# Reordering of the Vector engine's steady-state loop in the GLA phase (gate, layer norm, recurrence scan, output norm)

A Trainium2 kernel in raw Bass, reviewed for correctness before it was run.

## The reference

~~~python
import numpy as np
import jax
import jax.numpy as jnp
def _softmax(x, axis=-1):
    return jax.nn.softmax(x, axis=axis)
def _gelu(x):
    return jax.nn.gelu(x, approximate=True)
def _silu(x):
    return jax.nn.silu(x)
def _sigmoid(x):
    return jax.nn.sigmoid(x)
def _layernorm(x, axis=-1, eps=1e-05):
    m = jnp.mean(x, axis=axis, keepdims=True)
    v = jnp.var(x, axis=axis, keepdims=True)
    return (x - m) / jnp.sqrt(v + eps)
def _scatter_add(tgt, idx, src, axis=0):
    return tgt.at[idx].add(src)
def _segment_sum(src, seg, n):
    return jax.ops.segment_sum(src, seg, n)
kernel_name = 'mk_macaron_d2_jaxref_r8_7f5ae3'
def setup_inputs(seed: int=0):
    np.random.seed(seed)
    _w = jnp.asarray
    def _L0_attn_setup():
        import jax, jax.numpy as jnp
        import numpy as np
        B, T, DIM, H = (4, 128, 128, 16)
        D = DIM // H
        def _lin(x, Wt, bias):
            return x @ Wt.T + bias
        def _l2norm(x, eps=1e-12):
            n = jnp.sqrt(jnp.sum(x * x, axis=-1, keepdims=True))
            return x / jnp.maximum(n, eps)
        key = jax.random.key(seed)
        ks = jax.random.split(key, 18)
        W = lambda k: jax.random.normal(k, (DIM, DIM), jnp.float32) * 0.02
        b = lambda k: jax.random.normal(k, (DIM,), jnp.float32) * 0.02
        return {'x': jax.random.normal(ks[0], (B, T, DIM), jnp.float32), 'Wsq': W(ks[1]), 'bsq': b(ks[2]), 'Wsk': W(ks[3]), 'bsk': b(ks[4]), 'Wsv': W(ks[5]), 'bsv': b(ks[6]), 'Wg': jax.random.normal(ks[7], (H, DIM), jnp.float32) * 0.02, 'bg': jax.random.normal(ks[8], (H,), jnp.float32) * 0.02, 'Wq': W(ks[9]), 'bq': b(ks[10]), 'Wk': W(ks[11]), 'bk': b(ks[12]), 'Wv': W(ks[13]), 'bv': b(ks[14]), 'Wo': W(ks[15]), 'bo': b(ks[16]), 'temp': jnp.ones((1, H, 1, 1), jnp.float32)}
    _L0_attn_in = _L0_attn_setup()
    def _L0_ffn_setup():
        import jax, jax.numpy as jnp
        import numpy as np
        ALPHA = 1.0
        key = jax.random.key(seed)
        ks = jax.random.split(key, 7)
        B, S, IN, OUT = (8, 1024, 128, 128)
        RANK, DDIM, UDIM = (4, 100, 50)
        return {'hidden_states': jax.random.normal(ks[0], (B, S, IN), dtype=jnp.float32), 'W': jax.random.normal(ks[1], (OUT, IN), dtype=jnp.float32) * 0.02, 'b': jax.random.normal(ks[2], (OUT,), dtype=jnp.float32) * 0.02, 'lora_down': jax.random.normal(ks[3], (RANK, DDIM), dtype=jnp.float32) * 0.1, 'lora_up': jax.random.normal(ks[4], (UDIM, RANK), dtype=jnp.float32) * 0.1, 'down_aux': jax.random.normal(ks[5], (DDIM, IN), dtype=jnp.float32) * 0.03, 'up_aux': jax.random.normal(ks[6], (OUT, UDIM), dtype=jnp.float32) * 0.03}
    _L0_ffn_in = _L0_ffn_setup()
    def _L1_attn_setup():
        import jax, jax.numpy as jnp
        import numpy as np
        B, L, HID = (2, 256, 128)
        H = 16
        D = HID // H
        LR = 16
        EPS = 1e-05
        GLN = 16.0
        SCALE = D ** (-0.5)
        def _reference_tuple_inner(x, Wq, Wk, Wv, Wg1, Wg2, bg2, Wg, g_norm_w, Wo):
            Bb, Ll, Hid = x.shape
            q = (x @ Wq).reshape(Bb, Ll, H, D)
            k = (x @ Wk).reshape(Bb, Ll, H, D)
            v = (x @ Wv).reshape(Bb, Ll, H, D)
            gk = jax.nn.log_sigmoid(x @ Wg1 @ Wg2 + bg2).reshape(Bb, Ll, H, D) / GLN
            def step(S, inp):
                q_t, k_t, v_t, gk_t = inp
                S = jnp.exp(gk_t)[..., None] * S + k_t[..., None] * v_t[..., None, :]
                o_t = jnp.einsum('bhdv,bhd->bhv', S, q_t) * SCALE
                return (S, o_t)
            S0 = jnp.zeros((Bb, H, D, D), x.dtype)
            scan_in = tuple((jnp.moveaxis(t, 1, 0) for t in (q, k, v, gk)))
            S, o = jax.lax.scan(step, S0, scan_in)
            o = jnp.moveaxis(o, 0, 1)
            o = o * jax.lax.rsqrt(jnp.mean(o * o, axis=-1, keepdims=True) + EPS) * g_norm_w
            o = o.reshape(Bb, Ll, Hid)
            g = x @ Wg
            o = o * (g * jax.nn.sigmoid(g))
            o = o @ Wo
            return (o, S[:, None])
        key = jax.random.key(seed)
        ks = jax.random.split(key, 9)
        s = 0.02
        return {'x': jax.random.normal(ks[0], (B, L, HID), jnp.float32), 'Wq': jax.random.normal(ks[1], (HID, HID), jnp.float32) * s, 'Wk': jax.random.normal(ks[2], (HID, HID), jnp.float32) * s, 'Wv': jax.random.normal(ks[3], (HID, HID), jnp.float32) * s, 'Wg1': jax.random.normal(ks[4], (HID, LR), jnp.float32) * s, 'Wg2': jax.random.normal(ks[5], (LR, HID), jnp.float32) * s, 'bg2': jnp.zeros((HID,), jnp.float32), 'Wg': jax.random.normal(ks[6], (HID, HID), jnp.float32) * s, 'g_norm_w': jnp.ones((D,), jnp.float32), 'Wo': jax.random.normal(ks[7], (HID, HID), jnp.float32) * s}
    _L1_attn_in = _L1_attn_setup()
    def _L1_ffn_setup():
        import jax, jax.numpy as jnp
        import numpy as np
        B, N, DIM = (2, 256, 128)
        HEADS, DIM_HEAD, EXPERTS = (8, 64, 8)
        SCALE = DIM_HEAD ** (-0.5)
        key = jax.random.key(seed)
        ks = jax.random.split(key, 6)
        dim_inner = HEADS * DIM_HEAD
        return {'x': jax.random.normal(ks[0], (B, N, DIM), jnp.float32), 'w_q': jax.random.normal(ks[1], (DIM, dim_inner), jnp.float32) * 0.02, 'w_k': jax.random.normal(ks[2], (DIM, dim_inner), jnp.float32) * 0.02, 'w_gate': jax.random.normal(ks[3], (DIM, HEADS * EXPERTS), jnp.float32) * 0.02, 'value_experts': jax.random.normal(ks[4], (EXPERTS, HEADS, DIM, DIM_HEAD), jnp.float32) * 0.02, 'output_experts': jax.random.normal(ks[5], (EXPERTS, HEADS, DIM_HEAD, DIM), jnp.float32) * 0.02}
    _L1_ffn_in = _L1_ffn_setup()
    _d = {'L0_attn_x': _L0_attn_in['x'], 'L0_attn_Wsq': _L0_attn_in['Wsq'], 'L0_attn_bsq': _L0_attn_in['bsq'], 'L0_attn_Wsk': _L0_attn_in['Wsk'], 'L0_attn_bsk': _L0_attn_in['bsk'], 'L0_attn_Wsv': _L0_attn_in['Wsv'], 'L0_attn_bsv': _L0_attn_in['bsv'], 'L0_attn_Wg': _L0_attn_in['Wg'], 'L0_attn_bg': _L0_attn_in['bg'], 'L0_attn_Wq': _L0_attn_in['Wq'], 'L0_attn_bq': _L0_attn_in['bq'], 'L0_attn_Wk': _L0_attn_in['Wk'], 'L0_attn_bk': _L0_attn_in['bk'], 'L0_attn_Wv': _L0_attn_in['Wv'], 'L0_attn_bv': _L0_attn_in['bv'], 'L0_attn_Wo': _L0_attn_in['Wo'], 'L0_attn_bo': _L0_attn_in['bo'], 'L0_attn_temp': _L0_attn_in['temp'], 'L0_ffn_W': _L0_ffn_in['W'], 'L0_ffn_b': _L0_ffn_in['b'], 'L0_ffn_lora_down': _L0_ffn_in['lora_down'], 'L0_ffn_lora_up': _L0_ffn_in['lora_up'], 'L0_ffn_down_aux': _L0_ffn_in['down_aux'], 'L0_ffn_up_aux': _L0_ffn_in['up_aux'], 'L1_attn_Wq': _L1_attn_in['Wq'], 'L1_attn_Wk': _L1_attn_in['Wk'], 'L1_attn_Wv': _L1_attn_in['Wv'], 'L1_attn_Wg1': _L1_attn_in['Wg1'], 'L1_attn_Wg2': _L1_attn_in['Wg2'], 'L1_attn_bg2': _L1_attn_in['bg2'], 'L1_attn_Wg': _L1_attn_in['Wg'], 'L1_attn_g_norm_w': _L1_attn_in['g_norm_w'], 'L1_attn_Wo': _L1_attn_in['Wo'], 'L1_ffn_w_q': _L1_ffn_in['w_q'], 'L1_ffn_w_k': _L1_ffn_in['w_k'], 'L1_ffn_w_gate': _L1_ffn_in['w_gate'], 'L1_ffn_value_experts': _L1_ffn_in['value_experts'], 'L1_ffn_output_experts': _L1_ffn_in['output_experts']}
    _x0 = _d['L0_attn_x']
    _d['L0_attn_x'] = jax.random.normal(jax.random.fold_in(jax.random.key(seed), 1), (16, 256, 128), dtype=_x0.dtype)
    del _x0
    return _d
def reference(L0_attn_x, L0_attn_Wsq, L0_attn_bsq, L0_attn_Wsk, L0_attn_bsk, L0_attn_Wsv, L0_attn_bsv, L0_attn_Wg, L0_attn_bg, L0_attn_Wq, L0_attn_bq, L0_attn_Wk, L0_attn_bk, L0_attn_Wv, L0_attn_bv, L0_attn_Wo, L0_attn_bo, L0_attn_temp, L0_ffn_W, L0_ffn_b, L0_ffn_lora_down, L0_ffn_lora_up, L0_ffn_down_aux, L0_ffn_up_aux, L1_attn_Wq, L1_attn_Wk, L1_attn_Wv, L1_attn_Wg1, L1_attn_Wg2, L1_attn_bg2, L1_attn_Wg, L1_attn_g_norm_w, L1_attn_Wo, L1_ffn_w_q, L1_ffn_w_k, L1_ffn_w_gate, L1_ffn_value_experts, L1_ffn_output_experts):
    def _L0_attn_ref(x, Wsq, bsq, Wsk, bsk, Wsv, bsv, Wg, bg, Wq, bq, Wk, bk, Wv, bv, Wo, bo, temp):
        import jax, jax.numpy as jnp
        import numpy as np
        B, T, DIM, H = (4, 128, 128, 16)
        D = DIM // H
        def _lin(x, Wt, bias):
            return x @ Wt.T + bias
        def _l2norm(x, eps=1e-12):
            n = jnp.sqrt(jnp.sum(x * x, axis=-1, keepdims=True))
            return x / jnp.maximum(n, eps)
        Bx, Tx, C = x.shape
        nh, hd = (H, C // H)
        sq = _lin(x, Wsq, bsq).reshape(Bx, Tx, nh, hd)
        sk = _lin(x, Wsk, bsk).reshape(Bx, Tx, nh, hd)
        sv = _lin(x, Wsv, bsv).reshape(Bx, Tx, nh, hd)
        g = jnp.exp(-jax.nn.softplus(_lin(x, Wg, bg)))
        def step(M, inp):
            g_t, k_t, v_t, q_t = inp
            M = g_t[..., None, None] * M + k_t[..., None] * v_t[..., None, :]
            h = jnp.einsum('bhd,bhde->bhe', q_t, M)
            return (M, h)
        xs = (g.transpose(1, 0, 2), sk.transpose(1, 0, 2, 3), sv.transpose(1, 0, 2, 3), sq.transpose(1, 0, 2, 3))
        M0 = jnp.zeros((Bx, nh, hd, hd), x.dtype)
        _, hs = jax.lax.scan(step, M0, xs)
        Hseq = hs.transpose(1, 0, 2, 3).reshape(Bx, Tx, C)
        Q = _lin(Hseq, Wq, bq).reshape(Bx, Tx, nh, hd).transpose(0, 2, 1, 3)
        K = _lin(Hseq, Wk, bk).reshape(Bx, Tx, nh, hd).transpose(0, 2, 1, 3)
        V = _lin(x, Wv, bv).reshape(Bx, Tx, nh, hd).transpose(0, 2, 1, 3)
        Q = _l2norm(Q)
        K = _l2norm(K)
        scores = jnp.einsum('bhqd,bhkd->bhqk', Q, K) * jax.nn.softplus(temp)
        attn = jax.nn.softmax(scores, axis=-1)
        out = jnp.einsum('bhqk,bhkd->bhqd', attn, V).transpose(0, 2, 1, 3).reshape(Bx, Tx, C)
        return _lin(out, Wo, bo)
    def _L0_ffn_ref(hidden_states, W, b, lora_down, lora_up, down_aux, up_aux):
        import jax, jax.numpy as jnp
        import numpy as np
        ALPHA = 1.0
        lilora_weight = up_aux @ (lora_up @ (lora_down @ down_aux))
        base = jnp.einsum('bsi,oi->bso', hidden_states, W) + b
        delta = jnp.einsum('bsi,oi->bso', hidden_states, lilora_weight)
        return base + ALPHA * delta
    def _L1_attn_ref(x, Wq, Wk, Wv, Wg1, Wg2, bg2, Wg, g_norm_w, Wo):
        import jax, jax.numpy as jnp
        import numpy as np
        B, L, HID = (2, 256, 128)
        H = 16
        D = HID // H
        LR = 16
        EPS = 1e-05
        GLN = 16.0
        SCALE = D ** (-0.5)
        def _reference_tuple_inner(x, Wq, Wk, Wv, Wg1, Wg2, bg2, Wg, g_norm_w, Wo):
            Bb, Ll, Hid = x.shape
            q = (x @ Wq).reshape(Bb, Ll, H, D)
            k = (x @ Wk).reshape(Bb, Ll, H, D)
            v = (x @ Wv).reshape(Bb, Ll, H, D)
            gk = jax.nn.log_sigmoid(x @ Wg1 @ Wg2 + bg2).reshape(Bb, Ll, H, D) / GLN
            def step(S, inp):
                q_t, k_t, v_t, gk_t = inp
                S = jnp.exp(gk_t)[..., None] * S + k_t[..., None] * v_t[..., None, :]
                o_t = jnp.einsum('bhdv,bhd->bhv', S, q_t) * SCALE
                return (S, o_t)
            S0 = jnp.zeros((Bb, H, D, D), x.dtype)
            scan_in = tuple((jnp.moveaxis(t, 1, 0) for t in (q, k, v, gk)))
            S, o = jax.lax.scan(step, S0, scan_in)
            o = jnp.moveaxis(o, 0, 1)
            o = o * jax.lax.rsqrt(jnp.mean(o * o, axis=-1, keepdims=True) + EPS) * g_norm_w
            o = o.reshape(Bb, Ll, Hid)
            g = x @ Wg
            o = o * (g * jax.nn.sigmoid(g))
            o = o @ Wo
            return (o, S[:, None])
        return _reference_tuple_inner(x, Wq, Wk, Wv, Wg1, Wg2, bg2, Wg, g_norm_w, Wo)[0]
    def _L1_ffn_ref(x, w_q, w_k, w_gate, value_experts, output_experts):
        import jax, jax.numpy as jnp
        import numpy as np
        B, N, DIM = (2, 256, 128)
        HEADS, DIM_HEAD, EXPERTS = (8, 64, 8)
        SCALE = DIM_HEAD ** (-0.5)
        b, n, _ = x.shape
        q = (x @ w_q).reshape(b, n, HEADS, DIM_HEAD).transpose(0, 2, 1, 3)
        k = (x @ w_k).reshape(b, n, HEADS, DIM_HEAD).transpose(0, 2, 1, 3)
        gates = jax.nn.sigmoid((x @ w_gate).reshape(b, n, HEADS, EXPERTS).transpose(0, 2, 1, 3))
        sel = jnp.argmax(gates, axis=-1)
        gm = jax.nn.one_hot(sel, EXPERTS, dtype=x.dtype) * gates
        values = jnp.einsum('bhne,ehdk,bnd->bhnk', gm, value_experts, x)
        sim = jnp.einsum('bhid,bhjd->bhij', q * SCALE, k)
        causal_mask = jnp.triu(jnp.ones((n, n), dtype=bool), 1)
        sim = jnp.where(causal_mask, jnp.finfo(sim.dtype).min, sim)
        attn = jax.nn.softmax(sim, axis=-1)
        out = jnp.einsum('bhij,bhjk->bhik', attn, values)
        out = jnp.einsum('bhne,ehkd,bhnk->bhnd', gm, output_experts, out)
        return out.sum(axis=1)
    x = L0_attn_x
    x = x + 0.5 * _L0_ffn_ref(_layernorm(x, axis=-1), L0_ffn_W, L0_ffn_b, L0_ffn_lora_down, L0_ffn_lora_up, L0_ffn_down_aux, L0_ffn_up_aux)
    x = x + _L0_attn_ref(_layernorm(x, axis=-1), L0_attn_Wsq, L0_attn_bsq, L0_attn_Wsk, L0_attn_bsk, L0_attn_Wsv, L0_attn_bsv, L0_attn_Wg, L0_attn_bg, L0_attn_Wq, L0_attn_bq, L0_attn_Wk, L0_attn_bk, L0_attn_Wv, L0_attn_bv, L0_attn_Wo, L0_attn_bo, L0_attn_temp)
    x = x + 0.5 * _L0_ffn_ref(_layernorm(x, axis=-1), L0_ffn_W, L0_ffn_b, L0_ffn_lora_down, L0_ffn_lora_up, L0_ffn_down_aux, L0_ffn_up_aux)
    x = x + 0.5 * _L1_ffn_ref(_layernorm(x, axis=-1), L1_ffn_w_q, L1_ffn_w_k, L1_ffn_w_gate, L1_ffn_value_experts, L1_ffn_output_experts)
    x = x + _L1_attn_ref(_layernorm(x, axis=-1), L1_attn_Wq, L1_attn_Wk, L1_attn_Wv, L1_attn_Wg1, L1_attn_Wg2, L1_attn_bg2, L1_attn_Wg, L1_attn_g_norm_w, L1_attn_Wo)
    x = x + 0.5 * _L1_ffn_ref(_layernorm(x, axis=-1), L1_ffn_w_q, L1_ffn_w_k, L1_ffn_w_gate, L1_ffn_value_experts, L1_ffn_output_experts)
    return x
_drawn_inputs = setup_inputs
def setup_inputs(seed=0):
    import zlib
    import numpy as np
    out = dict(_drawn_inputs(seed))
    spreads = {'L0_attn_temp': (1.0, 0.6), 'L1_attn_bg2': (0.0, 2.0), 'L1_attn_g_norm_w': (1.0, 0.6)}
    factors = {'L0_attn_Wsq': 8.0,
     'L0_attn_bsq': 8.0,
     'L0_attn_Wsk': 8.0,
     'L0_attn_bsk': 8.0,
     'L0_attn_Wsv': 8.0,
     'L0_attn_bsv': 8.0,
     'L0_attn_Wg': 8.0,
     'L0_attn_bg': 8.0,
     'L0_attn_Wq': 8.0,
     'L0_attn_bq': 8.0,
     'L0_attn_Wk': 8.0,
     'L0_attn_bk': 36.109,
     'L0_attn_Wv': 8.0,
     'L0_attn_bv': 8.0,
     'L0_attn_Wo': 8.0,
     'L0_attn_bo': 2.771,
     'L0_ffn_b': 2.936,
     'L0_ffn_lora_down': 3.921,
     'L0_ffn_lora_up': 4.35,
     'L0_ffn_down_aux': 3.687,
     'L0_ffn_up_aux': 4.036,
     'L1_attn_Wg1': 27.886,
     'L1_attn_Wg2': 25.097,
     'L1_ffn_w_q': 8.0,
     'L1_ffn_w_k': 8.0,
     'L1_ffn_w_gate': 8.0,
     'L1_ffn_value_experts': 8.0,
     'L1_ffn_output_experts': 8.0}
    for name, (base, spread) in spreads.items():
        noise = np.random.default_rng([zlib.crc32(name.encode()), seed]).standard_normal(out[name].shape)
        drawn = base * np.exp(spread * noise) if base else spread * noise
        out[name] = jnp.asarray(drawn.astype(out[name].dtype))
    for name, factor in factors.items():
        out[name] = (out[name] * factor).astype(out[name].dtype)
    return out
~~~

## The kernel before

This version passed the check below.

Parts that the change does not touch are left out, as marked.

~~~python
from contextlib import ExitStack
import numpy as np
import concourse.bass as bass
from concourse import mybir
ALU = mybir.AluOpType
ACT = mybir.ActivationFunctionType
F32 = mybir.dt.float32
F32R = mybir.dt.float32r
BF16 = mybir.dt.bfloat16
U32 = mybir.dt.uint32
AX_X = mybir.AxisListType.X
P = 128
B, T, C = 16, 256, 128
TILES = T // P
LN_EPS = 1e-5
H, D = 16, 8
GLA_RANK = 16
GLA_NORM = 16.0
RMS_EPS = 1e-5
L2_FLOOR = 1e-24
ROOT_SCALE = 2.0 ** 18
LANES = P // 32
GROUPS = H // LANES
SPLIT = 4
EXP_SAFE = 80.0
EH, EK, NE = 8, 64, 8
PAIRS = EH // 2
BLOCKS = 3
MASKED = -1e30
FFN_TILES = 4
AHEAD = 4
LOG_EXP_SET = "natural_log_exp_and_others"
# ... lines 33 to 53 left out
def ln_stats(dve, chain, s, x_tiles, tiles):
# ... lines 55 to 59 left out
    chain.link(ins)
    dve.tensor_scalar(s.var_eps[:, 0:tiles], s.mean_var[:, 0:tiles, 1], LN_EPS, None,
                      ALU.add).then_inc(s.var_ready, 1)
def ln_apply(dve, s, x_tiles, tiles, n):
# ... lines 64 to 94 left out
class Ctx:
    def __init__(self, nc, k, phase, kind=None):
        self.nc, self.k, self.phase, self.kind, self.stack = nc, k, phase, kind or phase, ExitStack()
    def __enter__(self):
# ... lines 99 to 102 left out
    def sb(self, name, shape, dt=F32):
        return self.stack.enter_context(self.nc.sbuf_tensor(f"{self.phase}_{name}", shape, dt))
    def sem(self, name):
        kept = self.k.sems.setdefault(self.kind, {})
        if name not in kept:
            kept[name] = self.k.stack.enter_context(self.nc.semaphore(f"{self.kind}_{name}"))
# ... lines 109 to 114 left out
EARLY_WEIGHTS = ("ffn_WT", "ffn_b", "lora_downT", "down_aux", "lora_upT", "up_auxT", "bqk", "bv", "gnorm", "temp",
                 "gla_bg", "ident")
def phase_load(nc, k, dram):
    with Ctx(nc, k, "load") as c, nc.Block() as block:
# ... lines 119 to 166 left out
        def _(dve):
# ... lines 168 to 178 left out
            chain.link(dve.tensor_tensor(k.w_ffn[:], k.bank[2][:, 0:C], w["ffn_WT"][:], ALU.add))
            dve.tensor_scalar(k.w_ffn[:], k.w_ffn[:], 0.5, None, ALU.mult)
            for t in range(FFN_TILES):
                dve.tensor_scalar(k.b_ffn[:, t, :], k.bank[7][:, 0:C], 0.5, None, ALU.mult)
            dve.tensor_scalar(k.minus_bg[:], w["gla_bg"][:], -1.0, None, ALU.mult)
            dve.wait_ge(act_step, 4)
            chain.link(dve.tensor_tensor(t3[:], t2[:], t1[:], ALU.add))
            dve.tensor_scalar(k.exp_shift[:], t3[:], EXP_SAFE, 0.0, ALU.subtract, ALU.max)
            for t in range(TILES):
                dve.memset(k.l2_scale[:, 1, t, :], ROOT_SCALE ** 0.5)
                ins = dve.tensor_scalar(k.l2_scale[:, 0, t, :], t3[:], ROOT_SCALE ** 0.5, None, ALU.mult)
            chain.link(ins)
            chain.link(dve.tensor_scalar(k.exp_shift[:], k.exp_shift[:], -1.0, None, ALU.mult))
        @block.scalar
        def _(act):
# ... lines 194 to 199 left out
            act.activation(t2[:], t2[:], ACT.Ln, bias=1.0).then_inc(act_step, 1)
def phase_ffn(nc, k, name, late=None, split=None, kind="ffn"):
    steps = B * TILES // FFN_TILES
    with Ctx(nc, k, name, kind) as c, nc.Block() as block:
# ... lines 204 to 271 left out
        def _(act):
# ... lines 273 to 278 left out
            with act.Fori(0, steps) as i:
                norm_copy(i + 1)
                if split:
                    act.activation(part(split[1], i), part(split[0], i), ACT.Copy).then_inc(high_made, 1)
def outer_and_scan(dve, s, v_banks, v_bias, n):
    dve.wait_ge(s.qkT_ready, of(n))
    dve.wait_ge(s.prod_ready, before(n, 2, 2))
    for chunk in range(D // 2):
        dve.wait_ge(s.v_ready, of(n, chunk + 1, D // 2))
        for e in (2 * chunk, 2 * chunk + 1):
            v = v_banks[chunk % 2][:, (e % 2) * T:(e % 2 + 1) * T]
            if v_bias is None:
                ins = dve.tensor_tensor(s.kv[:, e, :], v, s.kT[:], ALU.mult)
            else:
# ... lines 293 to 300 left out
def query_states(pool, s, n):
    half = D // 2
    pool.wait_ge(s.sum_ready, before(n))
    for j in range(2):
        pool.wait_ge(s.scan_done, of(n, half * (j + 1), D))
        e = slice(half * j, half * (j + 1))
        pool.tensor_tensor(s.prod[:, e, :], s.M[:, e, :], s.qT[:].unsqueeze(1).broadcast_to([P, half, T]),
                           ALU.mult).then_inc(s.prod_ready, 1)
def spread_values(pe, s, v_banks, w_v, n, chunk):
    if chunk >= 2:
        pe.wait_ge(s.kv_done, of(n, 2 * (chunk - 1), D))
    for e in (2 * chunk, 2 * chunk + 1):
        ins = pe.matmul(v_banks[chunk % 2][:, (e % 2) * T:(e % 2 + 1) * T], w_v[:, e, :], s.nT[:],
                        start=True, stop=True)
    ins.then_inc(s.v_ready, 1)
# ... lines 316 to 336 left out
def phase_mixer(nc, k, name, kind="mixer"):
    w = k.w
    with Ctx(nc, k, name, kind) as c, nc.Block() as block:
# ... lines 340 to 369 left out
        k_banks = [k.bank[2], k.bank[5]]
        score_bank, o_bank, misc, proj, v_banks = k.bank[0:3], k.bank[3], k.bank[4], k.bank[5], k.bank[6:8]
        sum_bank = [o_bank, misc]
        o_rows = [v_banks[t][:, :].rearrange("p (h e) -> p h e", h=H) for t in range(TILES)]
        @block.tensor
        def _(pe):
# ... lines 376 to 379 left out
            def project(n):
# ... lines 381 to 391 left out
                for chunk in range(2):
                    spread_values(pe, s, v_banks, w["mix_v"], n, chunk)
            def spread_rest(n, chunk):
                spread_values(pe, s, v_banks, w["mix_v"], n, chunk)
            def sum_states(n, half):
                pe.wait_ge(s.prod_ready, of(n, half + 1, 2))
                if half == 0:
                    pe.wait_ge(s.kv_done, of(n, D, D))
                for e in range(half * D // 2, (half + 1) * D // 2):
                    ins = pe.matmul(v_banks[1][:, 0:T], w["sum_d"][:, e, :], s.prod[:, e, :], start=(e == 0), stop=(e == D - 1))
                if half == 1:
                    ins.then_inc(s.sum_ready, 1)
            def rows(n):
                for t in range(TILES):
                    ins = pe.matmul(v_banks[0][:, t * C:(t + 1) * C], s.nT[:, t * P:(t + 1) * P], w["v"][:], start=True, stop=True)
                ins.then_inc(s.v_rows, 1)
                pe.wait_ge(s.hT_ready, of(n))
# ... lines 409 to 452 left out
            def turn_back(i):
                pe.wait_ge(s.oT_ready, of(i, GROUPS, GROUPS))
                pe.wait_ge(s.hT_ready, of(i + 2))
                for t in range(TILES):
                    for g in range(GROUPS):
                        ins = pe.transpose(v_banks[t][:, g * P:(g + 1) * P], s.oT[:, g, t * P:(t + 1) * P], w["ident"][:])
                ins.then_inc(s.o_rows, 1)
            def turn_o(i):
# ... lines 461 to 503 left out
        def _(act):
# ... lines 505 to 531 left out
            def h_copy(n):
                act.wait_ge(s.sum_ready, of(n))
                act.activation(s.hT[:], v_banks[1][:, 0:T], ACT.Copy).then_inc(s.hT_ready, 1)
            def square(n):
                act.wait_ge(s.qk_sb, of(n))
# ... lines 537 to 599 left out
        def _(dve):
# ... lines 601 to 605 left out
            def norm_stats(n):
                ln_stats(dve, chain, s, x_tile(k, n), TILES)
            def norm_apply(n):
                ln_apply(dve, s, x_tile(k, n), TILES, n)
            def qk_rows(n):
# ... lines 611 to 613 left out
                dve.wait_ge(s.v_rows, of(n))
                dve.tensor_tensor(s.v[:], v_banks[0][:, 0:TILES * C].rearrange("p (g e) -> p g e", e=D),
                                  k.bv_rows[:].rearrange("p t (h e) -> p (t h) e", e=D), ALU.add).then_inc(s.v_read, 1)
                dve.wait_ge(s.qk_sq_ready, of(n))
# ... lines 618 to 652 left out
            norm_stats(0)
            norm_apply(0)
            norm_stats(1)
            outer_and_scan(dve, s, v_banks, w["mix_bv"], 0)
            norm_apply(1)
            qk_rows(0)
            split_parts(0)
            norm_stats(2)
            outer_and_scan(dve, s, v_banks, w["mix_bv"], 1)
            norm_apply(2)
            v_copy(0)
            k_copy(0)
            first = chain.n
            with dve.Fori(0, B) as i:
                chain.start(9 * i + first)
                qk_rows(i + 1)
                norm_stats(i + 3)
                outer_and_scan(dve, s, v_banks, w["mix_bv"], i + 2)
                split_parts(i + 1)
                norm_apply(i + 3)
                weighted(i)
                v_copy(i + 1)
# ... lines 675 to 678 left out
def phase_moe(nc, k, name, kind="moe"):
    w = k.w
    CAUSAL = BLOCKS * P
    SEL = TILES * NE
    SPREADS = PAIRS * NE // 2
    ORDER = [(t, e) for e in range(NE) for t in range(TILES)]
    last_of = [max(j for j, (t, _) in enumerate(ORDER) if t == tile) for tile in range(TILES)]
    with Ctx(nc, k, name, kind) as c, nc.Block() as block:
# ... lines 687 to 929 left out
        def _(dve):
# ... lines 931 to 935 left out
            def sigmoid(n):
                dve.wait_ge(s.gate_exp_ready, of(n))
                chain.link(dve.tensor_scalar(s.gates[:], s.gates[:], 1.0, None, ALU.add))
                chain.link(dve.reciprocal(s.gates[:], s.gates[:]))
            def top(n):
# ... lines 941 to 986 left out
                    dve.wait_ge(s.spread_ready, of(i, g + 1, SPREADS))
                    dve.wait_ge(s.picked_used, of(i, g - 2, SPREADS))
                    dve.tensor_tensor(s.picked[:, g % 3], two[g % 2][:, :].rearrange("p (j t) -> p j t", t=T),
                                      s.oT[:, g // (NE // 2), :].unsqueeze(1).broadcast_to([P, 2, T]), ALU.mult).then_inc(s.picked_ready, 1)
                    if g in between:
                        between[g](i + 1)
                dve.wait_ge(s.picked_used, of(i, SPREADS, SPREADS))
                for t in range(TILES):
                    ins = dve.scalar_tensor_tensor(x_tile(k, i)(t), acc[t], 0.5, x_tile(k, i)(t), ALU.mult, ALU.add)
                ins.then_inc(s.x_done, 1)
                assert chain.n == 9, chain.n
def phase_gla(nc, k, name, kind="gla"):
    w = k.w
    with Ctx(nc, k, name, kind) as c, nc.Block() as block:
        s = Stage()
        s.minus_half = k.minus_half
        ln_buffers(s, c, TILES)
        recurrence_buffers(s, c)
        s.low = c.sb("low", [GLA_RANK, T])
        s.gate_exp = c.sb("gate_exp", [P, TILES * C])
        s.gate = c.sb("gate", [P, TILES * C])
        s.oT = c.sb("oT", [P, T])
        s.o_sq = c.sb("o_sq", [P, TILES * C])
        s.ms = c.sb("ms", [P, TILES * H])
        s.guess = c.sb("guess", [P, TILES * H])
        s.rs = c.sb("rs", [P, TILES * H])
        s.on = c.sb("on", [P, TILES, C])
        s.gated = c.sb("gated", [P, TILES, C])
        s.onT = c.sb("onT", [P, T])
        s.low_psum, s.low_ready, s.gate_psum, s.gate_exp_ready, s.gate_ready = c.sems(
            "low_psum", "low_ready", "gate_psum", "gate_exp_ready", "gate_ready")
        s.o_sq_ready, s.z_ready, s.guess_ready, s.on_ready, s.gated_ready = c.sems(
            "o_sq_ready", "z_ready", "guess_ready", "on_ready", "gated_ready")
        s.on_turned, s.onT_ready, s.out_ready, s.x_done, s.oT_ready = c.sems(
            "on_turned", "onT_ready", "out_ready", "x_done", "oT_ready")
        s.o_rows = c.sem("o_rows")
        o_bank, out_bank, gate_bank, z_bank, misc, proj, v_banks = *k.bank[0:6], k.bank[6:8]
        o_heads = o_bank[:, 0:TILES * C].rearrange("p (g e) -> p g e", e=D)
        @block.tensor
        def _(pe):
            for sem, per in ((s.v_ready, D // 2), (s.sum_ready, 1), (s.qkz_ready, 1), (s.low_psum, 1),
                             (s.gate_psum, 1), (s.on_turned, 1), (s.out_ready, 1), (s.o_rows, 1)):
                credit(pe, sem, per)
            def turn_norm(n):
                pe.wait_ge(s.norm_ready, n + 1)
                pe.wait_ge(s.nT_ready, before(n))
                for t in range(TILES):
                    ins = pe.transpose(misc[:, t * P:(t + 1) * P], s.norm[:, t, :], w["ident"][:])
                ins.then_inc(s.norm_used, 1)
            def project(n):
                pe.wait_ge(s.nT_ready, of(n))
                pe.wait_ge(s.qkT_ready, before(n))
                pe.wait_ge(s.z_read, before(n))
                pe.matmul(z_bank[0:GLA_RANK, 0:T], w["gla_g1"][:], s.nT[:], start=True, stop=True).then_inc(s.low_psum, 1)
                pe.matmul(proj[:, 0:T], w["gla_q"][:], s.nT[:], start=True, stop=True)
                pe.matmul(proj[:, T:2 * T], w["gla_k"][:], s.nT[:], start=True, stop=True)
                pe.wait_ge(s.low_ready, of(n))
                pe.matmul(z_bank[:, T:2 * T], w["gla_g2"][:], s.low[:], start=True, stop=True).then_inc(s.qkz_ready, 1)
                pe.wait_ge(s.kv_done, before(n, D, D))
                for chunk in range(2):
                    spread_values(pe, s, v_banks, w["gla_v"], n, chunk)
            def project_gate(n):
                pe.wait_ge(s.gate_ready, before(n))
                for t in range(TILES):
                    ins = pe.matmul(gate_bank[:, t * C:(t + 1) * C], s.nT[:, t * P:(t + 1) * P], w["gla_gate"][:], start=True, stop=True)
                ins.then_inc(s.gate_psum, 1)
            def spread_rest(n):
                for chunk in range(2, D // 2):
                    spread_values(pe, s, v_banks, w["gla_v"], n, chunk)
            def sum_states(n):
                pe.wait_ge(s.on_ready, before(n))
                pe.wait_ge(s.prod_ready, of(n, 2, 2))
                for e in range(D):
                    ins = pe.matmul(o_bank[:, T:2 * T], w["sum_d"][:, e, :], s.prod[:, e, :], start=(e == 0), stop=(e == D - 1))
                ins.then_inc(s.sum_ready, 1)
            def turn_rows(n):
                pe.wait_ge(s.oT_ready, of(n))
                for t in range(TILES):
                    ins = pe.transpose(o_bank[:, t * C:(t + 1) * C], s.oT[:, t * P:(t + 1) * P], w["ident"][:])
                ins.then_inc(s.o_rows, 1)
            def output(i):
                pe.wait_ge(s.gated_ready, of(i))
                for t in range(TILES):
                    ins = pe.transpose(misc[:, T + t * P:T + (t + 1) * P], s.gated[:, t, :], w["ident"][:])
                ins.then_inc(s.on_turned, 1)
                pe.wait_ge(s.onT_ready, of(i))
                pe.wait_ge(s.x_done, before(i))
                for t in range(TILES):
                    ins = pe.matmul(out_bank[:, t * C:(t + 1) * C], s.onT[:, t * P:(t + 1) * P], w["gla_o"][:], start=True, stop=True)
                ins.then_inc(s.out_ready, 1)
            turn_norm(0)
            project(0)
            spread_rest(0)
            project_gate(0)
            turn_norm(1)
            project(1)
            with pe.Fori(0, B) as i:
                sum_states(i)
                spread_rest(i + 1)
                turn_rows(i)
                project_gate(i + 1)
                turn_norm(i + 2)
                project(i + 2)
                output(i)
        @block.scalar
        def _(act):
            for sem, per in ((s.nT_ready, 1), (s.qkT_ready, 1), (s.z_read, 1), (s.z_parts, 1), (s.decay_ready, 1),
                             (s.low_ready, 1), (s.gate_exp_ready, 1), (s.o_sq_ready, 1), (s.onT_ready, 1),
                             (s.guess_ready, 1), (s.oT_ready, 1)):
                credit(act, sem, per)
            nc.scalar.preload_act_table_set(LOG_EXP_SET)
            chain = Chain(act, s.act_step)
            def norm_copy(n):
                act.wait_ge(s.norm_used, n + 1)
                act.activation(s.nT[:], misc[:, 0:T], ACT.Copy).then_inc(s.nT_ready, 1)
            def low_copy(n):
                act.wait_ge(s.low_psum, of(n))
                act.activation(s.low[:], z_bank[0:GLA_RANK, 0:T], ACT.Copy).then_inc(s.low_ready, 1)
            def project(n):
                act.wait_ge(s.qkz_ready, of(n))
                act.activation(s.z_relu[:], z_bank[:, T:2 * T], ACT.Relu, bias=k.minus_bg[:], scale=-1.0)
                act.activation(s.z_exp[:], z_bank[:, T:2 * T], ACT.Abs, bias=w["gla_bg"][:]).then_inc(s.z_read, 1)
                act.wait_ge(s.z_read, of(n))
                chain.link(act.activation(s.z_exp[:], s.z_exp[:], ACT.Exp, scale=-1.0))
                act.activation(s.z_exp[:], s.z_exp[:], ACT.Ln, bias=1.0).then_inc(s.z_parts, 1)
                act.wait_ge(s.kv_done, before(n, D, D))
                act.activation(s.kT[:], proj[:, T:2 * T], ACT.Copy)
            def q_and_decay(n):
                act.wait_ge(s.prod_ready, before(n, 2, 2))
                act.activation(s.qT[:], proj[:, 0:T], ACT.Copy).then_inc(s.qkT_ready, 1)
                act.wait_ge(s.softplus_ready, of(n))
                act.activation(s.decay[:], s.softplus[:], ACT.Exp, scale=-1.0 / GLA_NORM).then_inc(s.decay_ready, 1)
            def gate_exp(n):
                act.wait_ge(s.gate_psum, of(n))
                act.activation(s.gate_exp[:], gate_bank[:, 0:TILES * C], ACT.Exp, scale=-1.0).then_inc(s.gate_exp_ready, 1)
            norm_copy(0)
            low_copy(0)
            project(0)
            q_and_decay(0)
            gate_exp(0)
            norm_copy(1)
            low_copy(1)
            project(1)
            q_and_decay(1)
            first = chain.n
            with act.Fori(0, B) as i:
                chain.start(2 * i + first)
                act.wait_ge(s.sum_ready, of(i))
                act.activation(s.oT[:], o_bank[:, T:2 * T], ACT.Copy, scale=D ** -0.5).then_inc(s.oT_ready, 1)
                act.wait_ge(s.o_rows, of(i))
                act.activation(s.o_sq[:], o_bank[:, 0:TILES * C], ACT.Square).then_inc(s.o_sq_ready, 1)
                root_guess(act, chain, s, s.ms, i)
                gate_exp(i + 1)
                norm_copy(i + 2)
                low_copy(i + 2)
                project(i + 2)
                act.wait_ge(s.on_turned, of(i))
                act.activation(s.onT[:], misc[:, T:2 * T], ACT.Copy).then_inc(s.onT_ready, 1)
                q_and_decay(i + 2)
                assert chain.n == 2
        @block.gpsimd
        def _(pool):
            forget(pool, k, "moe")
            for sem, per in ((s.softplus_ready, 1), (s.prod_ready, 2), (s.gated_ready, 1)):
                credit(pool, sem, per)
            def softplus(n):
                pool.wait_ge(s.z_parts, of(n))
                pool.tensor_tensor(s.softplus[:], s.z_relu[:], s.z_exp[:], ALU.add).then_inc(s.softplus_ready, 1)
            ln_power(pool, s, TILES, 0)
            softplus(0)
            query_states(pool, s, 0)
            ln_power(pool, s, TILES, 1)
            softplus(1)
            with pool.Fori(0, B) as i:
                ln_power(pool, s, TILES, i + 2)
                query_states(pool, s, i + 1)
                pool.wait_ge(s.on_ready, of(i))
                pool.wait_ge(s.gate_ready, of(i))
                pool.tensor_tensor(s.gated[:].rearrange("p t c -> p (t c)"), s.on[:].rearrange("p t c -> p (t c)"), s.gate[:],
                                   ALU.mult).then_inc(s.gated_ready, 1)
                softplus(i + 2)
        @block.vector
        def _(dve):
            for sem, per in ((s.kv_done, D), (s.scan_done, D), (s.gate_ready, 1), (s.z_ready, 1), (s.on_ready, 1),
                             (s.x_done, 1)):
                credit(dve, sem, per)
            chain = Chain(dve, s.dve_step)
            def norm_stats(n):
                ln_stats(dve, chain, s, x_tile(k, n), TILES)
            def norm_apply(n):
                ln_apply(dve, s, x_tile(k, n), TILES, n)
            norm_stats(0)
            norm_apply(0)
            outer_and_scan(dve, s, v_banks, None, 0)
            norm_stats(1)
            norm_apply(1)
            first = chain.n
            with dve.Fori(0, B) as i:
                chain.start(9 * i + first)
                norm_stats(i + 2)
                outer_and_scan(dve, s, v_banks, None, i + 1)
                dve.wait_ge(s.gate_exp_ready, of(i))
                chain.link(dve.tensor_scalar(s.gate[:], s.gate_exp[:], 1.0, None, ALU.add))
                chain.link(dve.reciprocal(s.gate[:], s.gate[:]))
                chain.link(dve.tensor_tensor(s.gate[:], gate_bank[:, 0:TILES * C], s.gate[:], ALU.mult))
                dve.tensor_tensor(s.gate[:], s.gate[:], k.gnorm_rows[:].rearrange("p t c -> p (t c)"), ALU.mult).then_inc(s.gate_ready, 1)
                dve.wait_ge(s.o_sq_ready, of(i))
                chain.link(dve.tensor_reduce(s.ms[:], s.o_sq[:].rearrange("p (g e) -> p g e", e=D), AX_X, ALU.add))
                dve.tensor_scalar(s.ms[:], s.ms[:], 1.0 / D, RMS_EPS, ALU.mult, ALU.add).then_inc(s.z_ready, 1)
                chain.link(refine_root(dve, chain, s, s.ms, i))
                dve.tensor_tensor(s.on[:].rearrange("p t (h e) -> p (t h) e", e=D), o_heads,
                                  s.rs[:].unsqueeze(2).broadcast_to([P, TILES * H, D]), ALU.mult).then_inc(s.on_ready, 1)
                norm_apply(i + 2)
                dve.wait_ge(s.out_ready, of(i))
                dve.tensor_tensor(x_seq(k, i), x_seq(k, i), out_bank[:, 0:TILES * C], ALU.add).then_inc(s.x_done, 1)
                assert chain.n == 9, chain.n
def phase_store(nc, k, out):
    with Ctx(nc, k, "store") as c, nc.Block() as block:
        stored = c.sem("stored")
        @block.sync
        def _(sp):
            sp.dma_start(out.rearrange("b (t p) c -> p (b t) c", p=P), k.x[:, 0:B * TILES, :]).then_inc(stored, 16)
            sp.wait_ge(stored, 16)
def build(nc, dram, out):
    k = Stage()
    k.sems, k.stack = {}, ExitStack()
    with k.stack, Ctx(nc, k, "all") as c:
        k.bank = [c.stack.enter_context(nc.psum_tensor(f"bank{i}", [P, 512], F32)) for i in range(8)]
        k.x = c.sb("x", [P, B * TILES + AHEAD * TILES, C])
        k.w = {n: c.sb("w_" + n, list(a.shape), a.dtype) for n, a in dram.items() if n != "x"}
        k.minus_half = c.sb("minus_half", [P, 64])
        k.ones_row = c.sb("ones_row", [1, P])
        k.w_ffn = c.sb("w_ffn", [P, C])
        k.b_ffn = c.sb("b_ffn", [P, FFN_TILES, C])
        k.bqk_rows = c.sb("bqk_rows", [P, TILES, 2 * C])
        k.bv_rows = c.sb("bv_rows", [P, TILES, C])
        k.gnorm_rows = c.sb("gnorm_rows", [P, TILES, C])
        k.l2_scale = c.sb("l2_scale", [P, 2, TILES, H])
        k.exp_shift = c.sb("exp_shift", [P, H])
        k.minus_bg = c.sb("minus_bg", [P, 1])
        k.vaug = c.sb("vaug", [P, TILES, H, 32])
        k.values = c.sb("values", [P, TILES, EH, EK])
        phase_load(nc, k, dram)
        phase_ffn(nc, k, "ffn_a", late={n: a for n, a in dram.items() if n != "x" and n not in EARLY_WEIGHTS})
        phase_mixer(nc, k, "mixer")
        k.experts_high = c.sb("experts_high", [P, NE, EH * EK], F32R)
        k.experts_low = c.sb("experts_low", [P, NE, EH * EK], F32R)
        phase_ffn(nc, k, "ffn_b", split=(k.w["moe_v"], k.experts_high, k.experts_low))
        phase_moe(nc, k, "moe_a")
        phase_gla(nc, k, "gla")
        phase_moe(nc, k, "moe_b")
        phase_store(nc, k, out)
def layouts(a):
    def recur_v(w):
        return np.repeat(w.reshape(C, H, D).transpose(0, 2, 1), D, axis=2)
    w = {
        "ffn_WT": a["L0_ffn_W"].T, "ffn_b": a["L0_ffn_b"][None],
        "lora_downT": a["L0_ffn_lora_down"].T, "down_aux": a["L0_ffn_down_aux"],
        "lora_upT": a["L0_ffn_lora_up"].T, "up_auxT": a["L0_ffn_up_aux"].T,
        "mix_q": a["L0_attn_Wsq"].T, "mix_k": a["L0_attn_Wsk"].T,
        "mix_bq": a["L0_attn_bsq"][:, None], "mix_bk": a["L0_attn_bsk"][:, None],
        "mix_g": np.repeat(a["L0_attn_Wg"].T, D, axis=1), "mix_bg": np.repeat(a["L0_attn_bg"], D)[:, None],
        "mix_v": recur_v(a["L0_attn_Wsv"].T),
        "mix_bv": np.repeat(a["L0_attn_bsv"].reshape(H, D), D, axis=0),
        "qk": np.concatenate([a["L0_attn_Wq"].T, a["L0_attn_Wk"].T], axis=1),
        "bqk": np.concatenate([a["L0_attn_bq"], a["L0_attn_bk"]])[None],
        "v": a["L0_attn_Wv"].T, "bv": a["L0_attn_bv"][None],
        "o": a["L0_attn_Wo"].T, "bo": a["L0_attn_bo"][None],
        "temp": a["L0_attn_temp"].reshape(1, H),
        "gla_q": a["L1_attn_Wq"], "gla_k": a["L1_attn_Wk"], "gla_v": recur_v(a["L1_attn_Wv"]),
        "gla_g1": a["L1_attn_Wg1"], "gla_g2": a["L1_attn_Wg2"], "gla_bg": a["L1_attn_bg2"][:, None],
        "gla_gate": a["L1_attn_Wg"], "gnorm": np.tile(a["L1_attn_g_norm_w"], H)[None], "gla_o": a["L1_attn_Wo"],
        "moe_q": a["L1_ffn_w_q"], "moe_k": a["L1_ffn_w_k"], "moe_gate": a["L1_ffn_w_gate"],
        "moe_v": a["L1_ffn_value_experts"].transpose(2, 0, 1, 3).reshape(P, NE, EH * EK),
        "moe_o": a["L1_ffn_output_experts"].transpose(1, 2, 0, 3).reshape(PAIRS, P, NE, C).transpose(1, 0, 2, 3),
    }
    w = {n: np.ascontiguousarray(v) for n, v in w.items()}
    w["ident"] = np.eye(P, dtype=np.float32)
    ch = np.arange(P)
    same_head = ch[:, None] // D == ch[None, :] // D
    w["sum_d"] = np.stack([same_head & (ch[None, :] % D == e) for e in range(D)], 1).astype(np.float32)
    return w
def kernel(**inputs):
    import ml_dtypes
    import concourse.bacc as _bacc
    from concourse.bass_utils import run_bass_kernel_spmd as _run
    a = {n: np.asarray(v) for n, v in inputs.items()}
    w = layouts(a)
    bf = ml_dtypes.bfloat16
    w["ident_bf"] = np.eye(P, dtype=bf)
    i = np.arange(P)
    w["mask_rows"] = np.where(i[None, :] > i[:, None], MASKED, 0.0).astype(bf)
    he = np.arange(EH * NE)
    pair, e, m = np.meshgrid(np.arange(PAIRS), np.arange(NE), np.arange(P), indexing="ij")
    w["spread"] = (he[:, None, None, None] == ((2 * pair + m // EK) * NE + e)[None]).astype(bf)
    w["rank"] = np.broadcast_to(NE - np.arange(NE, dtype=np.float32), (P, TILES * EH, NE))
    w = {n: np.ascontiguousarray(v) for n, v in w.items()}
    nc = _bacc.Bacc("TRN2", target_bir_lowering=False, num_devices=1)
    w["x"] = np.ascontiguousarray(a["L0_attn_x"])
    dram = {n: nc.dram_tensor("in_" + n, v.shape, mybir.dt.from_np(v.dtype), kind="ExternalInput").ap()
            for n, v in w.items()}
    out = nc.dram_tensor("out", (B, T, C), F32, kind="ExternalOutput").ap()
    build(nc, dram, out)
    r = _run(nc, [{"in_" + n: v for n, v in w.items()}], core_ids=[0])
    return r.results[0]["out"]
~~~

## The change

The change rearranges one trip of the Vector engine's loop in `phase_gla`. The output gate of sequence i and the layer norm of sequence i + 2 now come ahead of `outer_and_scan(i + 1)`, instead of after it and after the output normalisation. This lets `project_gate(i + 1)` and `turn_norm(i + 2)` find their inputs ready when TensorE reaches them, and it fills time in which the Vector engine would wait for the next scan's inputs. The arithmetic and the semaphore counts per trip stay as they were.

~~~diff
--- before.py
+++ after.py
@@ -1183,21 +1183,21 @@
             first = chain.n
             with dve.Fori(0, B) as i:
                 chain.start(9 * i + first)
                 norm_stats(i + 2)
-                outer_and_scan(dve, s, v_banks, None, i + 1)
                 dve.wait_ge(s.gate_exp_ready, of(i))
                 chain.link(dve.tensor_scalar(s.gate[:], s.gate_exp[:], 1.0, None, ALU.add))
                 chain.link(dve.reciprocal(s.gate[:], s.gate[:]))
                 chain.link(dve.tensor_tensor(s.gate[:], gate_bank[:, 0:TILES * C], s.gate[:], ALU.mult))
                 dve.tensor_tensor(s.gate[:], s.gate[:], k.gnorm_rows[:].rearrange("p t c -> p (t c)"), ALU.mult).then_inc(s.gate_ready, 1)
+                norm_apply(i + 2)
+                outer_and_scan(dve, s, v_banks, None, i + 1)
                 dve.wait_ge(s.o_sq_ready, of(i))
                 chain.link(dve.tensor_reduce(s.ms[:], s.o_sq[:].rearrange("p (g e) -> p g e", e=D), AX_X, ALU.add))
                 dve.tensor_scalar(s.ms[:], s.ms[:], 1.0 / D, RMS_EPS, ALU.mult, ALU.add).then_inc(s.z_ready, 1)
                 chain.link(refine_root(dve, chain, s, s.ms, i))
                 dve.tensor_tensor(s.on[:].rearrange("p t (h e) -> p (t h) e", e=D), o_heads,
                                   s.rs[:].unsqueeze(2).broadcast_to([P, TILES * H, D]), ALU.mult).then_inc(s.on_ready, 1)
-                norm_apply(i + 2)
                 dve.wait_ge(s.out_ready, of(i))
                 dve.tensor_tensor(x_seq(k, i), x_seq(k, i), out_bank[:, 0:TILES * C], ALU.add).then_inc(s.x_done, 1)
                 assert chain.n == 9, chain.n
 def phase_store(nc, k, out):
~~~

## The check

The check is the build for the chip, then a run in the instruction-level simulator with its race detector on. The run must end, and the outputs must be finite and agree with the reference within bounds. The ways it can end:

A. it passes
B. a data race: two accesses to the same memory (SBUF, PSUM or DRAM) that nothing orders, a PSUM bank conflict among them
C. a semaphore race: a wait that different increments can meet, or an increment or clear that is not ordered with a wait and can change what the wait sees
D. deadlock or hang: instructions wait on each other for ever, whether the build finds the cycle, the simulator stops, or the run times out
E. NaN or inf turns up in an output or on the way
F. wrong values: finite, but they differ from the reference by more than the check allows
G. a read of memory that was never written or still holds another tile's data, or an access out of bounds
H. the build refuses the kernel: no space, an operand or instruction that the hardware rules do not allow, or a check of the builder such as low-precision accumulation
I. the chip stops the program with an error

## The review, before the run

The same instructions run once per trip in a new order: stats(i+2), gate(i), norm(i+2), scan(i+1), output norm(i), residual(i). Two things could break. A wait moved forward could close a cycle, or an ordering that the old sequence gave for free could be lost.

**Deadlock, gate.** `dve.wait_ge(s.gate_exp_ready, of(i))` needs ScalarE's `gate_exp(i)`. That runs in the prologue for i = 0 and in trip i-1 otherwise. It needs `project_gate(i)`, which waits only for `gate_ready` of i-1. Nothing from DVE trip i is needed.

**Deadlock, norm.** `norm_apply(i + 2)` needs `ln_power(i + 2)`, the first Pool work of trip i, ahead of `query_states(i + 1)`. Pool gets there after `softplus(i + 1)`, which needs `z_parts(i+1)`. ScalarE's `project(i + 1)` gives that in trip i-1 and waits for kv of i, not i+1. For trip 0 the chain is norm_apply(1), PE project(1), ACT project(1), softplus(1), ln_power(2), all without DVE's scan(1).

**Deadlock, scan against output norm.** `turn_rows(i)` follows `spread_rest(i + 1)`, which waits for `kv_done` of i+1. So scan(i+1) must precede the `o_sq_ready` wait, and it still does. Scan(i+1) needs `qkT_ready` of i+1 (ACT, trip i-1) and v chunks 2 and 3, which follow `sum_states(i)`. That needs `on_ready` of i-1 and prod of i, both from earlier work.

**`s.gate`.** Pool reads gate i-1 in `gated(i-1)`. DVE overwrites it in trip i after `dve.wait_ge(s.out_ready, of(i))` of trip i-1. PE's `output` raised that after `gated_ready`. Safe.

**`gate_bank`, `s.gate_exp`.** PE rewrites the bank only after `gate_ready` of i, and ACT rewrites `gate_exp` only after the following `gate_psum`. Safe.

**`s.norm`.** DVE writes norm(i+2) while PE might still transpose norm(i+1). For i ≥ 1, `out_ready` of i-1 follows `turn_norm(i + 1)` in PE program order. In trip 0, `gate_exp_ready` of 0 does not cover `turn_norm(1)`. Formerly `outer_and_scan(1)` covered it through `qkT_ready`. Now it rests on a wait inside `ln_apply`, whose body is omitted. `norm_used` is counted raw from the transposes, and `ln_apply` receives `n`. FFN has no scan to order this reuse, so a wait on `norm_used >= n` there is very likely. This place deserves the least trust.

**`mean_var`, `var_eps`, `rstd`.** One norm is open at a time: stats(i+3) still follows norm_apply(i+2) on DVE, and `ln_power` waits for the new stats. Safe.

**PE running further ahead.** `norm_ready` now comes before scan(i+1) and `on(i)`, so project(i+2) may overlap them.
- `v_banks` are covered by `pe.wait_ge(s.kv_done, before(n, D, D))`.
- `proj` is covered by `qkT_ready`, and `z_bank` by `z_read` and `low_ready`.
- `kT` is covered by ACT's `kv_done` wait; the scan still running reads kv and decay.
- `qT` and `decay` are covered by `prod_ready` of i+1, which Pool raises after every scan of i+1.
- `z_relu` and `z_exp` are covered because ACT passed `softplus_ready` of i+1.
- `o_bank` is covered by `on_ready` in `sum_states(i+1)`.

**Bank collisions.** The Trainium skill's "PSUM — Partial Sum Buffer" page forbids two engines in one bank and quadrant at once. In `misc`, project(i+2) waits for `nT_ready` before `output(i)` writes the other half. The onT copy ends before PE's output matmuls and thus before the next `turn_norm`. In `o_bank`, ACT's Square ends before DVE's read, through `o_sq_ready` and `z_ready`.

**Counts.** The moved calls carry the same links and the assertion remains `chain.n == 9`; `start(9 * i + first)` still fits. Each semaphore keeps its producer and its increments per trip.

**Same-engine hazards.** Among the new neighbours, gate then norm share no buffers, nor do norm then scan. Dependent gate operations still use `chain.link`.

**Numerics, shapes, bounds.** The operations and operands are unchanged. Norms 16 and 17 read the same AHEAD tiles of `x` as before.

Chances: A 0.90, B 0.05, C 0.01, D 0.02, E 0.003, F 0.01, G 0.003, H 0.003, I 0.001.

Forecast: A

## The result

The version passed the check.

## An earlier try

An earlier version of this change failed with a data race:

~~~text
PsumBankConflict: PSUM bank conflict (core 0): Activation READ(bank4) and the earlier PE WRITE(bank4) both use PSUM bank 4, partitions 0-31, and nothing orders them: the earlier instruction is PE instruction #5848 and engine Activation is only synchronized with PE instructions through #5846. Two engines may not access one 2048-byte PSUM bank within the same 32-partition quadrant at the same time, reads included and whether or not their bytes overlap (here partitions 0-127 on PE and 0-127 on Activation): the bank is one single-ported RAM per partition and the hardware does not arbitrate. On trn2 the NEFF runs to completion and NRT reports TRAINIUM_NC_ERROR_TYPE_PSUM_COLLISION (NRT_EXEC_COMPLETED_WITH_ERR, code 1004), a colliding read can return corrupted data and a colliding Activation or DVE write is mostly dropped; measured for every pairing of a PE write, an Activation read or write and a DVE read or write in one block, clean across quadrants and across banks. Order the two with a semaphore wait, or put them on different banks. (neuron-cc's scheduler fences such pairs, in a pass concourse does not run; Tile serializes the accesses to each PSUM bank.)
[cut]
~~~

From that version to this one:

~~~diff
--- before.py
+++ after.py
@@ -1080,20 +1080,20 @@
             project_gate(0)
             turn_norm(1)
             project(1)
             with pe.Fori(0, B) as i:
                 sum_states(i)
                 spread_rest(i + 1)
                 turn_rows(i)
                 project_gate(i + 1)
                 turn_norm(i + 2)
+                project(i + 2)
                 output(i)
-                project(i + 2)
         @block.scalar
         def _(act):
             for sem, per in ((s.nT_ready, 1), (s.qkT_ready, 1), (s.z_read, 1), (s.z_parts, 1), (s.decay_ready, 1),
                              (s.low_ready, 1), (s.gate_exp_ready, 1), (s.o_sq_ready, 1), (s.onT_ready, 1),
                              (s.guess_ready, 1), (s.oT_ready, 1)):
                 credit(act, sem, per)
             nc.scalar.preload_act_table_set(LOG_EXP_SET)
             chain = Chain(act, s.act_step)
             def norm_copy(n):
@@ -1132,22 +1132,22 @@
             with act.Fori(0, B) as i:
                 chain.start(2 * i + first)
                 act.wait_ge(s.sum_ready, of(i))
                 act.activation(s.oT[:], o_bank[:, T:2 * T], ACT.Copy, scale=D ** -0.5).then_inc(s.oT_ready, 1)
                 act.wait_ge(s.o_rows, of(i))
                 act.activation(s.o_sq[:], o_bank[:, 0:TILES * C], ACT.Square).then_inc(s.o_sq_ready, 1)
                 root_guess(act, chain, s, s.ms, i)
                 gate_exp(i + 1)
                 norm_copy(i + 2)
+                low_copy(i + 2)
+                project(i + 2)
                 act.wait_ge(s.on_turned, of(i))
                 act.activation(s.onT[:], misc[:, T:2 * T], ACT.Copy).then_inc(s.onT_ready, 1)
-                low_copy(i + 2)
-                project(i + 2)
                 q_and_decay(i + 2)
                 assert chain.n == 2
         @block.gpsimd
         def _(pool):
             forget(pool, k, "moe")
             for sem, per in ((s.softplus_ready, 1), (s.prod_ready, 2), (s.gated_ready, 1)):
                 credit(pool, sem, per)
             def softplus(n):
                 pool.wait_ge(s.z_parts, of(n))
@@ -1183,26 +1183,26 @@
             first = chain.n
             with dve.Fori(0, B) as i:
                 chain.start(9 * i + first)
                 norm_stats(i + 2)
                 dve.wait_ge(s.gate_exp_ready, of(i))
                 chain.link(dve.tensor_scalar(s.gate[:], s.gate_exp[:], 1.0, None, ALU.add))
                 chain.link(dve.reciprocal(s.gate[:], s.gate[:]))
                 chain.link(dve.tensor_tensor(s.gate[:], gate_bank[:, 0:TILES * C], s.gate[:], ALU.mult))
                 dve.tensor_tensor(s.gate[:], s.gate[:], k.gnorm_rows[:].rearrange("p t c -> p (t c)"), ALU.mult).then_inc(s.gate_ready, 1)
+                norm_apply(i + 2)
                 outer_and_scan(dve, s, v_banks, None, i + 1)
                 dve.wait_ge(s.o_sq_ready, of(i))
                 chain.link(dve.tensor_reduce(s.ms[:], s.o_sq[:].rearrange("p (g e) -> p g e", e=D), AX_X, ALU.add))
                 dve.tensor_scalar(s.ms[:], s.ms[:], 1.0 / D, RMS_EPS, ALU.mult, ALU.add).then_inc(s.z_ready, 1)
                 chain.link(refine_root(dve, chain, s, s.ms, i))
                 dve.tensor_tensor(s.on[:].rearrange("p t (h e) -> p (t h) e", e=D), o_heads,
                                   s.rs[:].unsqueeze(2).broadcast_to([P, TILES * H, D]), ALU.mult).then_inc(s.on_ready, 1)
-                norm_apply(i + 2)
                 dve.wait_ge(s.out_ready, of(i))
                 dve.tensor_tensor(x_seq(k, i), x_seq(k, i), out_bank[:, 0:TILES * C], ALU.add).then_inc(s.x_done, 1)
                 assert chain.n == 9, chain.n
 def phase_store(nc, k, out):
     with Ctx(nc, k, "store") as c, nc.Block() as block:
         stored = c.sem("stored")
         @block.sync
         def _(sp):
             sp.dma_start(out.rearrange("b (t p) c -> p (b t) c", p=P), k.x[:, 0:B * TILES, :]).then_inc(stored, 16)
~~~

## Which parts matter

Each of these was run through the same check:

- the change without its part at lines 1187 to 1187 (from `outer_and_scan(dve, s, v_banks, None, i + 1)`) of the kernel before: failed with a data race ("RaceCondition: Single-core race (core 0) / READ(gla_kv) without proper synchronization with prior op WRITE(gla_kv) which is DVE instruction #2505, but this READ is only synchronized with DVE instructions through #2501. / Prior Instruction I-3239 : DVE TensorTensor wait:S[gla_v_ready]>=R[DVE_tmp_3163] out=[dt.float32@gla_kv_set:[[2048, 128], [1, 256]]] in=[dt.float32@bank6_set:[[512, 128], [1, 256]], dt.float32@gla_kT_set:[[256, 128], [1, 256]]] op=AluOpType.mult  update:S[gla_kv_done]++1")
- the change without its part at lines 1193 to 1193 (from `dve.wait_ge(s.o_sq_ready, of(i))`) of the kernel before: deadlocked ("DeadlockException: Deadlock detected! / simulate(): machine quiescent with 17 timeline(s) still parked — deadlock: /   core 0 I-2801: parked on DeviceAcquire { device: Engine { engine: PE, component: WAIT_STAGE }, role: OTHER, parts: DeviceParts { mask: 65535, mode: 0 } }")
- the change without its part at lines 1199 to 1199 (from `norm_apply(i + 2)`) of the kernel before: failed with a data race ("RaceCondition: Single-core race (core 0) / WRITE(gla_norm) without proper synchronization with prior op READ(gla_norm) which is PE instruction #5845, but this WRITE is only synchronized with PE instructions through #5842. / Prior Instruction I-2818 :  PE Matmult wait:S[gla_nT_ready]>=R[PE_tmp_2814] out=[dt.float32@bank4_set:[[512, 128], [1, 128]]] in=[dt.float32@all_w_ident_set:[[128, 128], [1, 128]], dt.float32@gla_norm_set:[[256, 128], [1, 128]]] start_tensor_calc=True stop_tensor_calc=True is_transpose=True tile_size=(128, 128) tile_position=(0, 0) ")

## Why

The change moves calls only inside the Vector engine's loop, so what matters is which orderings the old sequence gave for free.

**The main loss.** Before, `norm_apply(i + 2)` came after `outer_and_scan(..., i + 1)` and after the write of `s.on`. TensorE's `pe.wait_ge(s.norm_ready, n + 1)` therefore implied that scan i+1 was over. Now it does not, but each reuse also has an explicit wait.
- `v_banks`: `spread_rest` waits at most for 2 * (3 - 1) = 4 of the 8 products of i+1. `pe.wait_ge(s.kv_done, before(n, D, D))` in `project(i + 2)` waits for all 8 before chunks 0 and 1 of i+2 are written.
- `s.kT`: `act.wait_ge(s.kv_done, before(n, D, D))` precedes the ScalarE copy.
- `s.qT` and `s.decay`: `act.wait_ge(s.prod_ready, before(n, 2, 2))` follows Pool's read of `qT` and the whole of `scan_done`.

These waits may not be the only order. ScalarE runs `root_guess(i)` before `norm_copy(i + 2)`; if its omitted body waits for `z_ready` of i, which the Vector engine raises after scan i+1, then `nT_ready` of i+2 follows the scan as well. No run dropped one of these waits, so none shows whether that would race.

**`misc` (bank 4).** TensorE runs `turn_norm(i + 2)`, `project(i + 2)`, `output(i)`. `project` begins with `pe.wait_ge(s.nT_ready, of(n))`, so ScalarE's `norm_copy` has read the bank before `output` transposes into its other half.

The earlier try put `output(i)` ahead of `project(i + 2)`. Then the only wait in `output` before its transposes was `pe.wait_ge(s.gated_ready, of(i))`, which says nothing about `norm_copy`. The run reported `PsumBankConflict` between an Activation read and a PE write of bank 4. The other ScalarE read, of the `onT` half, is fenced by `on_turned` and `onT_ready`, so `norm_copy` is the pair that fits. Different columns do not help. The conflict is per bank and quadrant, as the Trainium skill's "PSUM — Partial Sum Buffer" page states.

**`s.norm`.** A visible chain orders norm i+2 after TensorE's read of norm i+1. `ln_power(i + 2)` follows `softplus(i + 1)` on Pool; that waits for `z_parts`; ScalarE raises it after `qkz_ready`; TensorE raises that after `turn_norm(i + 1)`. The one assumption is that `ln_apply` waits for `ln_power`'s result.

The version that kept `norm_apply(i + 2)` in both places raced on `gla_norm` against a `turn_norm` transpose. The second call rewrites the buffer that TensorE has just been told to read, and any wait for n inside it is already met.

**Scan before the output norm.** In TensorE's trip, `sum_states(i)` and `spread_rest(i + 1)` stand before `turn_rows(i)`. In the Vector engine's trip the scan stands before `dve.wait_ge(s.o_sq_ready, of(i))`.

Leaving out the inserted lines removed both `norm_apply` and the scan, and the run deadlocked. By the code, TensorE sits in `spread_rest(i + 1)` for a `kv_done` that nobody raises, so `turn_rows(i)` and hence `o_sq_ready` never come. Placing the scan behind that wait would close the same loop (not run).

**One scan per trip.** Keeping the old call as well raced on `gla_kv`, with a write by a `DVE TensorTensor` as the prior operation.

**What is not settled.** The runs with a part left out duplicate or delete calls, so none tests a different order of the same calls. The earlier try also differed in several moves at once. The bodies of `ln_apply` and `ln_power` are left out, so the exact wait that guards `s.norm` is not shown. Nothing shows whether the new order is faster.

## On a chip

The pass gives no timing. The scan and the gate operations may now overlap other Pool work than before, and the Trainium skill's "SBUF — State Buffer" page says that a Vector instruction with two SBUF inputs and a Pool instruction that reads SBUF exclude each other. That costs time rather than correctness; whether the simulator models every chip hazard is not shown by anything here.

## The review in hindsight

The forecast was right. The step that decided it was the paragraph on TensorE running further ahead: it saw that `norm_ready` now precedes the scan and named an explicit wait for each buffer. It did not note that ScalarE's `root_guess(i)`, if it waits for `z_ready`, keeps `project(i + 2)` behind the scan anyway. Its line on `misc`, "project(i+2) waits for `nT_ready` before `output(i)` writes the other half", is the ordering that the earlier try had given up.

One step was weaker than it needed to be, in the place it trusted least. For `s.norm` in trip 0 it wrote "Now it rests on a wait inside `ln_apply`, whose body is omitted" which holds, and then argued from the FFN phase for a wait on `norm_used`. Yet its own deadlock paragraph had already traced TensorE `project(1)`, ScalarE `project(1)`, `softplus(1)`, `ln_power(2)`. Since `turn_norm(1)` stands before `project(1)` on TensorE, that chain orders the reuse, given only that `norm_apply(2)` waits for `ln_power(2)`.

It also listed the unchanged assertion under counts. By their signatures, `ln_apply` and `outer_and_scan` take no `chain`, and the versions that doubled or dropped those calls still reached the simulator, so `chain.n == 9` holds but cannot tell whether those two calls run once per trip.

## What to carry to other kernels

When a call that signals another engine moves ahead of other work, list everything its signal used to imply, and find the wait, or the chain of waits, that now orders each buffer that relied on it. Where two halves of one PSUM bank hold different data, check the order between all the bank's users and not only the columns: the earlier try failed, as its message is best read, because a TensorE write to one half passed ahead of the wait that covered ScalarE's read of the other. Before moving work behind a wait, follow that wait back through the other engines' program order to see whether it needs the work being moved.
